# A change to a kernel

A Trainium2 kernel in raw Bass. Each change is traced through the code before it is run; then its result is given, and at the end why.

## The inputs

From the reference program:

~~~python
kernel_name = 'mk_flamingo_gated_d1_seqx_r2_9a1a53'
~~~

The reference program's inputs, by name, type and shape:

~~~text
x: float32 [8, 512, 512]
ctx_1024: float32 [8, 512, 512]
g_xattn: float32 [1]
g_ffn: float32 [1]
L0_xattn_w_sim: float32 [1536]
L0_xattn_b_sim: float32 [1]
L0_xattn_W_qv: float32 [2048, 512]
L0_xattn_b_qv: float32 [512]
L0_ffn_Wq: float32 [512, 512]
L0_ffn_Wk: float32 [512, 512]
L0_ffn_Ws: float32 [512, 40]
L0_ffn_Wd: float32 [512, 40]
L0_ffn_Wv: float32 [5, 512, 64]
L0_ffn_Wo: float32 [5, 64, 512]
~~~

## The kernel

This version passes the check below. Parts that the changes do not touch are left out, as marked.

~~~python
from contextlib import ExitStack
from dataclasses import dataclass
import concourse.bass as bass
from concourse import mybir
F32 = mybir.dt.float32
F32R = mybir.dt.float32r
I32 = mybir.dt.int32
BF16 = mybir.dt.bfloat16
ALU = mybir.AluOpType
ACT = mybir.ActivationFunctionType
AX_X = mybir.AxisListType.X
P = 128
EPS = 1e-5
PASSES = ((0, 0), (0, 1), (1, 0))
def mean_rstd(dve, part, stats, size, mean, work, rstd, done, count):
    both, diff, var, guess = work[:, 0:2], work[:, 2], work[:, 3], work[:, 4]
    def written(n):
        dve.wait_ge(done, count + n)
    if part == 0:
        by_kind = stats.rearrange("p t k -> p k t")
        dve.tensor_tensor(both, by_kind[:, 1:3], by_kind[:, 4:6], ALU.add).then_inc(done, 1)
        dve.tensor_tensor(diff, by_kind[:, 1], by_kind[:, 4], ALU.subtract).then_inc(done, 1)
    elif part == 1:
        written(2)
        dve.tensor_scalar(mean, both[:, 0], 0.5, None, ALU.mult).then_inc(done, 1)
        dve.tensor_scalar(var, both[:, 1], 1.0 / size, EPS, ALU.mult, ALU.add).then_inc(done, 1)
        dve.tensor_tensor(diff, diff, diff, ALU.mult).then_inc(done, 1)
    elif part == 2:
        written(5)
        dve.scalar_tensor_tensor(var, diff, 0.25, var, ALU.mult, ALU.add).then_inc(done, 1)
    elif part == 3:
        written(6)
        dve.tensor_scalar(guess.bitcast(I32), var.bitcast(I32), 1, None, ALU.logical_shift_right).then_inc(done, 1)
    elif part == 4:
        written(7)
        dve.tensor_scalar(rstd.bitcast(I32), guess.bitcast(I32), -1.0, float(0x5F3759DF), ALU.mult,
                          ALU.add).then_inc(done, 1)
    else:
        written(part + 3)
        if part % 3 == 2:
            dve.tensor_tensor(guess, rstd, rstd, ALU.mult).then_inc(done, 1)
        elif part % 3 == 0:
            dve.scalar_tensor_tensor(guess, guess, -0.5, var, ALU.mult, ALU.mult).then_inc(done, 1)
        else:
            dve.scalar_tensor_tensor(rstd, guess, 1.5, rstd, ALU.add, ALU.mult).then_inc(done, 1)
# ... lines 46 to 48 left out
class Both:
    ident: object
# ... lines 51 to 55 left out
    tmp: object
    c_t2: object
    c_2: object
    es_t2: object
# ... lines 60 to 75 left out
def cross_attention(nc, block, both, x, ctx, ctx_t, g_xattn, w_sim, w_sim_cols, b_sim, w_qv, b_qv, x1, w_vsd, wq, wk):
    B, T, D = x.shape
    NT, ND = T // P, D // P
    assert NT == ND == 4
    with ExitStack() as mem:
        def sb(name, shape, dt=F32):
            return mem.enter_context(nc.sbuf_tensor(name, shape, dt))
        def sem(name):
            return mem.enter_context(nc.semaphore(name))
        ident, x1_norm, x1_stats = both.ident, both.x1_norm, both.x1_stats
        stage, spare, x_sb, tmp = both.stage, both.spare, both.x_sb, both.tmp
# ... lines 87 to 89 left out
        w2_col, w3_col = w_cols[:, 1, :], w_cols[:, 2, :]
# ... lines 91 to 95 left out
        wh = sb("wh", [P, 2, ND, D], F32R)
        weh = sb("weh", [P, 2, ND, D], F32R)
        wec = sb("wec", [P, 2, ND, D], F32R)
        e_t = sb("e_t", [P, ND, T])
        e_t2 = sb("e_t2", [P, 2, ND, T], F32R)
        es_t2, c_t2, c_2 = both.es_t2, both.c_t2, both.c_2
        a_t2 = es_t2
# ... lines 103 to 126 left out
        ps_f = mem.enter_context(nc.psum_tensor("ps_f", [P, 2, D], F32))
        ps_s = mem.enter_context(nc.psum_tensor("ps_s", [P, 2, T], F32))
        ps_h = mem.enter_context(nc.psum_tensor("ps_h", [P, 2, T], F32))
        ps_t = mem.enter_context(nc.psum_tensor("ps_t", [P, 4, P], F32))
        ps_b = mem.enter_context(nc.psum_tensor("ps_b", [P, T], F32))
        cols_loaded = sem("cols_loaded")
        dots_loaded = sem("dots_loaded")
        bias_loaded = sem("bias_loaded")
        wh_loaded = sem("wh_loaded")
        weh_loaded = sem("weh_loaded")
# ... lines 137 to 153 left out
        stats_done = sem("stats_done")
# ... lines 155 to 160 left out
        et_ps = sem("et_ps")
        et_copied = sem("et_copied")
        es_ready = sem("es_ready")
        es_hi = sem("es_hi")
        es_lo = sem("es_lo")
# ... lines 166 to 184 left out
        wec_ready = sem("wec_ready")
        wec_hi = sem("wec_hi")
        wec_lo = sem("wec_lo")
# ... lines 188 to 195 left out
        def cast_hi(act, pair, k, operand):
            return act.activation(pair[:, 0, k, :], operand[:, k, :], ACT.Copy)
        def take_lo(eng, pair, k, operand):
            return eng.tensor_tensor(pair[:, 1, k, :], operand[:, k, :], pair[:, 0, k, :].bitcast(F32), ALU.subtract)
# ... lines 200 to 203 left out
        def ctx_source(eng, b, t, first):
            if first:
                eng.wait_ge(c0_loaded[t], 16)
                return weh_raw
# ... lines 208 to 215 left out
        e_sb = stage
        wh_raw, weh_raw = we_raw, wc_raw
        @block.sync
        def _(sp):
            def load_x(b, first=False, second=False):
                for t in range(NT):
                    if second:
                        sp.wait_ge(et_ps, t + 1)
                        sp.wait_ge(ew1_ready, t + 1)
                    elif not first:
                        sp.wait_ge(c_lo, b * NT - NT + t + 1)
                    sp.dma_start(stage[:, t, :], of(x_dram, b)[:, t, :]).then_inc(slot_loaded[t], 16)
            def load_ctx_t(b):
                for k in range(ND):
                    sp.wait_ge(et_ps, b * NT + k + 1)
# ... lines 231 to 239 left out
            def load_first_ctx():
                for t in range(NT):
                    sp.dma_start(weh_raw[:, t, :], of(c_dram, 0)[:, t, :]).then_inc(c0_loaded[t], 16)
# ... lines 243 to 260 left out
            sp.dma_start(w_cols[:], w_sim_cols).then_inc(cols_loaded, 16)
            load_first_ctx_t()
            sp.dma_start(w1_row[:], w_sim[0:D].partition_broadcast(P)).then_inc(dots_loaded, 16)
            sp.dma_start(bsim_col[:], b_sim.partition_broadcast(P)).then_inc(dots_loaded, 16)
# ... lines 265 to 267 left out
            sp.dma_start(wh_raw[:], w_blocks[1]).then_inc(wh_loaded, 16)
# ... lines 269 to 273 left out
            sp.dma_start(weh_raw[:], w_blocks[2]).then_inc(weh_loaded, 16)
# ... lines 275 to 283 left out
            sp.wait_ge(wec_ready, B * ND)
            sp.dma_start(we_raw[:, :, 0:w_vsd.shape[1]], w_vsd.rearrange("(k p) n -> p k n", p=P)).then_inc(both.wx_loaded, 16)
            sp.dma_start(wc_raw[:], wq.rearrange("(k p) n -> p k n", p=P)).then_inc(both.wq_loaded, 16)
            sp.wait_ge(wec_lo, B * ND)
            sp.dma_start(tmp[:], wk.rearrange("(k p) n -> p k n", p=P)).then_inc(both.wk_loaded, 16)
# ... lines 289 to 291 left out
        def _(pool):
            pool.memset(ident[:], 0.0).then_inc(ident_ready, 1)
            pool.memset(ones[:], 1.0).then_inc(ident_ready, 1)
            pool.wait_ge(ident_ready, 2)
            pool.affine_select(out=ident[:], in_=ident[:], compare_op=ALU.not_equal, fill=1.0, base=0,
                               pattern=[[-1, P]], channel_multiplier=1).then_inc(ident_ready, 1)
            def ctx_lo(b, first=False):
                for t in range(NT):
                    pool.wait_ge(c_hi, b * NT + t + 1)
                    take_lo(pool, c_2, t, weh_raw if first else stage).then_inc(c_lo, 1)
            def weight_lo(pair, raw, before, tiles):
                for k in tiles:
                    pool.wait_ge(w_hi, before + k + 1)
                    take_lo(pool, pair, k, raw).then_inc(w_lo, 1)
            def row_lo(b, k):
                pool.wait_ge(et_hi, b * ND + k + 1)
                take_lo(pool, e_t2, k, e_t).then_inc(et_lo, 1)
# ... lines 309 to 311 left out
            def scaled_lo(b, k):
                pool.wait_ge(eh_hi, b * ND + k + 1)
                take_lo(pool, eh_t2, k, tmp).then_inc(eh_lo, 1)
# ... lines 315 to 319 left out
            def add_bias(b, t):
# ... lines 321 to 323 left out
                pool.tensor_tensor(x_sb[:, t, :], x_sb[:, t, :], bias_row[:], ALU.add).then_inc(xb_ready, 1)
            pool.wait_ge(ew1_biased, 1)
            ctx_lo(0, True)
            weight_lo(wh, wh_raw, 0, (0, 1))
            pool.wait_ge(newton, 2 * ROOT_STEPS)
            weight_lo(wh, wh_raw, 0, (2, 3))
            weight_lo(weh, weh_raw, ND, range(ND))
# ... lines 331 to 336 stand in the diff
            ctx_lo(1)
            add_bias(0, NT - 1)
            rows_lo(1)
            with pool.Fori(0, B - 2) as b:
                rest(b + 1)
                ctx_lo(b + 2)
                add_bias(b + 1, NT - 1)
                rows_lo(b + 2)
            rest(B - 1)
            add_bias(B - 1, NT - 1)
            for k in range(ND):
                pool.wait_ge(both.wq_hi, k + 1)
# ... lines 349 to 367 stand in the diff
                for k in tiles:
                    cast_hi(act, pair, k, raw).then_inc(w_hi, 1)
            def rows_hi(b, tiles):
                for k in tiles:
                    act.activation(e_t2[:, 0, k, :], e_t[:, k, :], ACT.Copy).then_inc(et_hi, 1)
            def softmax_exp(b, t):
                act.wait_ge(nmax_ready, b * NT + t + 1)
                if t >= 2:
                    act.wait_ge(at_ps, b * NT + t - 1)
                act.activation(a_sb[:, t % 2, :], ps_s[:, t % 2, :], ACT.Exp, bias=nmax[:, t:t + 1],
                               accum_out=den[:, t:t + 1]).then_inc(a_exp, 1)
            def probs_hi(b, t):
                act.wait_ge(at_ps, b * NT + t + 1)
                act.activation(a_t2[:, 0, :, t * P:(t + 1) * P], ps_t[:], ACT.Copy).then_inc(at_hi, 1)
# ... lines 382 to 405 stand in the diff
                        softmax_exp(b, t)
                    if t:
                        probs_hi(b, t - 1)
            def attended(b, first, more):
                if not first:
                    act.wait_ge(feat_ps, b * NT)
                    rows_hi(b, range(ND))
                for k in range(ND):
                    act.wait_ge(ht_ps, b * ND + k + 1)
                    act.activation(h_t2[:, 0, k, :], ps_h[:, k % 2, :], ACT.Copy).then_inc(ht_hi, 1)
                    if k == 0:
                        act.wait_ge(b_dve, b * 6 + 4)
                        act.activation(bexp[:], mtot[:], ACT.Exp, bias=ngmax[:, 0:1],
                                       accum_out=bsum[:, 0:1]).then_inc(bexp_ready, 1)
                    act.wait_ge(eh_ready, b * ND + k + 1)
                    act.activation(eh_t2[:, 0, k, :], tmp[:, k, :], ACT.Copy).then_inc(eh_hi, 1)
                for k in range(ND):
                    act.wait_ge(wec_ready, b * ND + k + 1)
                    act.activation(wec[:, 0, k, :], tmp[:, k, :], ACT.Copy).then_inc(wec_hi, 1)
                    if more and k in (1, 2):
                        if k == 1:
                            act.wait_ge(hc_ready, b * ND + ND)
                            act.wait_ge(et_lo, b * ND + ND)
                        copy_e(b + 1, k - 1)
            def front(b):
                for t in range(2, NT):
                    copy_e(b, t)
                for k in range(ND):
# ... lines 434 to 452 stand in the diff
                front(b + 1)
                softmax(b + 1)
                attended(b + 1, False, True)
            front(B - 1)
            softmax(B - 1)
            attended(B - 1, False, False)
            act.wait_ge(ahead_loaded, 16)
            act.wait_ge(x1_newton, ROOT_STEPS + 1)
            for t in range(NT):
                act.activation(stage[:, t, :], stage[:, t, :], ACT.Identity, bias=x1_norm[:, 1, t:t + 1],
                               scale=x1_norm[:, 0, t:t + 1]).then_inc(both.y_act, 1)
            act.wait_ge(both.wx_loaded, 16)
            act.wait_ge(ht_ps, B * ND)
            for k in range(ND):
                act.activation(c_2[:, 0, k, 0:w_vsd.shape[1]], we_raw[:, k, 0:w_vsd.shape[1]], ACT.Copy).then_inc(
                    both.wx_hi, 1)
            for t in range(NT):
                act.wait_ge(both.yt_ps, t + 1)
                act.activation(es_t2[:, 0, :, t * P:(t + 1) * P], turned_y[t].rearrange("p (k t) -> p k t", k=ND),
                               ACT.Copy).then_inc(both.yt_hi, 1)
# ... lines 473 to 476 left out
        def _(dve):
            def row_stats(b, t, first=False):
                if first:
                    first_x_loaded(dve, t)
                else:
                    stage_loaded(dve, b, t, 0)
                dve.bn_stats(stats[:, t, :], stage[:, t, :]).then_inc(stats_done, 1)
            def root(b, part):
                if part == 0:
                    dve.wait_ge(stats_done, b * NT + NT)
                mean_rstd(dve, part, stats[:], D, mean[:], work[:], rstd[:], newton, b * ROOT_STEPS)
            def normalise_x(b, t):
                if t == 0:
                    dve.wait_ge(newton, b * ROOT_STEPS + ROOT_STEPS)
                dve.tensor_scalar(e_sb[:, t, :], e_sb[:, t, :], mean[:, t:t + 1], rstd[:, t:t + 1],
                                  ALU.subtract, ALU.mult).then_inc(e_ready, 1)
            def row_dot(b, t, products=junk):
                dve.wait_ge(e_ready, b * NT + t + 1)
                if t >= 2:
                    dve.wait_ge(ew1_ready, b * NT + t - 1)
                dve.tensor_tensor_reduce(out=products[:, t % 2, :], in0=e_sb[:, t, :], in1=w1_row[:], scale=1.0,
                                         scalar=0.0, op0=ALU.mult, op1=ALU.add,
                                         accum_out=ew1[:, t:t + 1]).then_inc(ew1_ready, 1)
# ... lines 500 to 513 stand in the diff
                bias_dots(b)
# ... lines 515 to 541 stand in the diff
                    nmax_ready, 1)
            def invert(b, t):
                dve.wait_ge(a_exp, b * NT + t + 1)
                dve.reciprocal(rden[:, t:t + 1], den[:, t:t + 1]).then_inc(rden_ready, 1)
            def normalise(b, t):
                invert(b, t)
                dve.wait_ge(rden_ready, b * NT + t + 1)
                dve.tensor_scalar(a_sb[:, t % 2, :], a_sb[:, t % 2, :], rden[:, t:t + 1], None,
                                  ALU.mult).then_inc(a_ready, 1)
            def probs_lo(b, t):
                dve.wait_ge(at_hi, b * NT + t + 1)
                dve.tensor_tensor(a_t2[:, 1, :, t * P:(t + 1) * P], ps_t[:],
                                  a_t2[:, 0, :, t * P:(t + 1) * P].bitcast(F32), ALU.subtract).then_inc(at_lo, 1)
            def row_totals(b):
                dve.wait_ge(nmax_ready, b * NT + NT)
                dve.wait_ge(ew1_biased, b + 1)
                dve.scalar_tensor_tensor(mtot[:], nmax[:], -1.0, ew1[:], ALU.mult, ALU.add).then_inc(b_dve, 1)
            def row_totals_max(b):
# ... lines 560 to 585 stand in the diff
                probs_lo(0, 3)
                row_totals_max(0)
                for part in range(5, ROOT_PARTS):
                    root(1, part)
            def softmax(b, more):
                stats_after = {0: (0, 1), 1: (2, 3)}
                root_after = {2: range(7), 3: range(7, ROOT_PARTS)}
                row_max(b, 0)
                row_max(b, 1)
                for t in range(NT):
                    normalise(b, t)
                    if 2 <= t + 1 < NT:
                        row_max(b, t + 1)
                    if t == NT - 1:
                        row_totals(b)
                    if more:
                        for t_next in stats_after.get(t, ()):
                            row_stats(b + 1, t_next)
                        for part in root_after.get(t, ()):
                            root(b + 1, part)
                    probs_lo(b, t)
                    if t == 0:
                        residual(b - 1, 2)
                    if t == 1:
                        x1_row_stats(b - 1, 2)
                row_totals_max(b)
            def row_share(b, k):
                dve.tensor_tensor_reduce(out=junk[:, k % 2, :], in0=e_t[:, k, :], in1=ps_b[:], scale=1.0, scalar=0.0,
                                         op0=ALU.mult, op1=ALU.add, accum_out=hc[:, k:k + 1]).then_inc(hc_ready, 1)
            def attended(b, first, more):
                dve.wait_ge(b_pe, b * 4 + 1)
                dve.tensor_reduce(gmax[:], ps_b[0:1, 0:P], AX_X, ALU.max, negate=True).then_inc(b_dve, 1)
                if not first:
                    residual(b - 1, NT - 1)
                    x1_row_stats(b - 1, NT - 1)
                for k in range(ND):
                    if k == 0:
                        dve.wait_ge(b_pe, b * 4 + 2)
                        dve.tensor_copy(ngmax[:], ps_b[:, 0:1]).then_inc(b_dve, 1)
                    elif k == 1:
                        dve.wait_ge(b_pe, b * 4 + 3)
                        dve.reciprocal(rtot[:], ps_b[:, 0:1]).then_inc(b_dve, 1)
                        dve.wait_ge(b_dve, b * 6 + 5)
                        dve.tensor_scalar(batt[:], bexp[:], rtot[:, 0:1], None, ALU.mult).then_inc(b_dve, 1)
                    dve.wait_ge(ht_hi, b * ND + k + 1)
                    dve.tensor_tensor(h_t2[:, 1, k, :], ps_h[:, k % 2, :], h_t2[:, 0, k, :].bitcast(F32),
                                      ALU.subtract).then_inc(ht_lo, 1)
                    dve.tensor_tensor(tmp[:, k, :], ps_h[:, k % 2, :], e_t[:, k, :], ALU.mult).then_inc(eh_ready, 1)
                    if more and k < ND - 1:
                        normalise_x(b + 1, k)
# ... lines 636 to 642 left out
                if more:
                    normalise_x(b + 1, ND - 1)
                dve.wait_ge(wraw_loaded, 2 * 16)
                for k in range(ND + 1):
                    if k < ND:
                        dve.wait_ge(hc_ready, b * ND + k + 1)
                        dve.wait_ge(eh_lo, b * ND + k + 1)
                        dve.scalar_tensor_tensor(tmp[:, k, :], wc_raw[:, k, :], hc[:, k:k + 1], we_raw[:, k, :],
                                                 ALU.mult, ALU.add).then_inc(wec_ready, 1)
                    if k:
                        dve.wait_ge(wec_hi, b * ND + k)
                        take_lo(dve, wec, k - 1, tmp).then_inc(wec_lo, 1)
# ... lines 655 to 657 left out
            def residual(b, t):
                dve.wait_ge(xb_ready, b * NT + t + 1)
                dve.wait_ge(feat_ps, b * NT + t + 1)
                dve.scalar_tensor_tensor(x_sb[:, t, :], ps_f[:, t % 2, :], gate[:, 0:1], x_sb[:, t, :],
                                         ALU.mult, ALU.add).then_inc(x1_ready, 1)
            def x1_row_stats(b, t):
                dve.wait_ge(x1_ready, b * NT + t + 1)
                dve.bn_stats(x1_stats[:, t, :], x_sb[:, t, :]).then_inc(x1_stats_done, 1)
            def keep_stats(b):
                dve.wait_ge(x1_stats_done, b * NT + NT)
                dve.tensor_scalar(all_stats[:, bass.ds(b * NT, NT), :], x1_stats[:], 1.0, None,
                                  ALU.mult).then_inc(all_stats_done, 1)
            for t in range(NT):
# ... lines 671 to 689 stand in the diff
            for part in range(ROOT_PARTS):
                mean_rstd(dve, part, all_stats[:], D, all_mean[:], all_work[:], x1_norm[:, 0, before], x1_newton, 0)
            dve.wait_ge(x1_newton, ROOT_STEPS)
            dve.scalar_tensor_tensor(x1_norm[:, 1, before], all_mean[:], -1.0, x1_norm[:, 0, before], ALU.mult,
                                     ALU.mult).then_inc(x1_newton, 1)
            for t in range(NT):
                residual(B - 1, t)
                x1_row_stats(B - 1, t)
                if t == 1:
                    for k in range(ND):
                        dve.wait_ge(both.wx_hi, k + 1)
                        dve.tensor_tensor(c_2[:, 1, k, 0:w_vsd.shape[1]], we_raw[:, k, 0:w_vsd.shape[1]],
                                          c_2[:, 0, k, 0:w_vsd.shape[1]].bitcast(F32), ALU.subtract).then_inc(both.wx_lo, 1)
                    for t_next in range(NT):
                        cols = slice(t_next * P, (t_next + 1) * P)
                        dve.wait_ge(both.yt_hi, t_next + 1)
                        dve.tensor_tensor(es_t2[:, 1, :, cols], turned_y[t_next].rearrange("p (k t) -> p k t", k=ND),
                                          es_t2[:, 0, :, cols].bitcast(F32), ALU.subtract).then_inc(both.yt_lo, 1)
        @block.tensor
        def _(pe):
            pe.wait_ge(ident_ready, 3)
            def product(out, left, right, start, stop, ready=None):
                n = 0
                for k in range(ND):
                    if ready:
                        ready(k)
                    for l, r in PASSES:
                        n += 1
# ... lines 718 to 743 stand in the diff
                last.then_inc(at_ps, 1)
            def attend(b, k):
                if k == 0:
                    pe.wait_ge(at_lo, b * NT + NT)
                    pe.wait_ge(c_lo, b * NT + NT)
                if k >= 2:
                    pe.wait_ge(eh_ready, b * ND + k - 1)
                product(ps_h[:, k % 2, :], lambda l, j: c_2[:, l, j, k * P:(k + 1) * P],
                        lambda r, j: a_t2[:, r, j, :], True, True).then_inc(ht_ps, 1)
            def row_weights(b, step):
                if step == 0:
                    pe.wait_ge(b_dve, b * 6 + 2)
                    pe.transpose(ps_b[0:1, 0:P], pmax[:], ident[:]).then_inc(b_pe, 1)
                elif step == 1:
                    pe.wait_ge(b_dve, b * 6 + 3)
                    pe.matmul(ps_b[:, 0:1], ones[0:1, :], gmax[:], start=True, stop=True).then_inc(b_pe, 1)
                elif step == 2:
                    pe.wait_ge(bexp_ready, b + 1)
                    pe.matmul(ps_b[:, 0:1], ones[:], bsum[:], start=True, stop=True).then_inc(b_pe, 1)
                else:
                    pe.wait_ge(b_dve, b * 6 + 6)
                    for t in range(NT):
                        last = pe.matmul(ps_b[:, t * P:(t + 1) * P], batt[:, t:t + 1].broadcast_to([P, P]), ident[:],
                                         start=True, stop=True)
                    last.then_inc(b_pe, 1)
            def feats(b, t, part):
                out = ps_f[:, t % 2, :]
                cols = slice(t * P, (t + 1) * P)
                if part == 0:
# ... lines 773 to 775 left out
                    product(out, lambda l, k: h_t2[:, l, k, cols], lambda r, k: wh[:, r, k, :], True, False,
                            lambda k: pe.wait_ge(ht_lo, b * ND + k + 1))
                elif part == 1:
                    pe.wait_ge(w_lo, 2 * ND)
                    product(out, lambda l, k: eh_t2[:, l, k, cols], lambda r, k: weh[:, r, k, :], False, False,
                            lambda k: pe.wait_ge(eh_lo, b * ND + k + 1))
                else:
                    pe.wait_ge(wec_lo, b * ND + ND)
                    pe.wait_ge(et_lo, b * ND + ND)
                    product(out, lambda l, k: e_t2[:, l, k, cols], lambda r, k: wec[:, r, k, :], False,
                            True).then_inc(feat_ps, 1)
            def turn_y(t):
# ... lines 788 to 790 left out
                for k in range(ND):
                    last = pe.transpose(turned_y[t][:, k * P:(k + 1) * P], stage[:, t, k * P:(k + 1) * P], ident[:])
                last.then_inc(both.yt_ps, 1)
            LAST_FEATS = [(2, 2), (3, 0), (3, 1), (3, 2)]
            def first_feats(b, more):
# ... lines 796 to 798 left out
                for n, (t, part) in enumerate([(0, 0), (1, 0), (0, 1), (1, 1), (0, 2), (1, 2)]):
                    feats(b, t, part)
                    if more:
                        for t_next in {0: (0,), 1: (1,), 2: (2, 3)}.get(n, ()):
                            turn_e(b + 1, t_next)
                for part in range(2):
                    feats(b, 2, part)
                    if not more:
# ... lines 807 to 823 stand in the diff
                softmax(b + 1, False)
            first_feats(B - 1, False)
            for t, part in LAST_FEATS:
                feats(B - 1, t, part)
def expert_attention(nc, block, both, x1, g_ffn, wk, wo, out):
    B, T, D = x1.shape
    NT, ND = T // P, D // P
# ... lines 831 to 879 left out
    with ExitStack() as mem:
        def sb(name, shape, dt=F32):
            return mem.enter_context(nc.sbuf_tensor(name, shape, dt))
        def sem(name):
            return mem.enter_context(nc.semaphore(name + "_2"))
        ident, x1_norm, x1_stats, stage, spare = both.ident, both.x1_norm, both.x1_stats, both.stage, both.spare
# ... lines 886 to 891 left out
        y_t2 = both.es_t2
# ... lines 893 to 902 left out
        probs = both.tmp
# ... lines 904 to 971 left out
        def own_rows(name, half, k):
            return slice(0, HALF if (name, half, k) == ("wo", 1, LAST) else P)
# ... lines 974 to 984 left out
        def take_weight_lo(eng, name, k):
            eng.wait_ge(w_hi[name], k + 1)
            eng.tensor_tensor(weight_tile(name, 1, k), passing(name, 1, k),
                              weights[name][own_rows(name, 1, k), 0, k, :].bitcast(F32),
                              ALU.subtract).then_inc(w_lo[name], 1)
        def head_rows(a):
            return slice(a * DH, a * DH + DH)
# ... lines 992 to 995 left out
        def _(sp):
# ... lines 997 to 1028 left out
        def _(pool):
# ... lines 1030 to 1036 left out
            def mix_values(b, p, first=False):
# ... lines 1038 to 1047 left out
                for e in range(E):
                    pool.tensor_tensor(v_tmp[:] if e else acc, xv[:, :, e, :].unsqueeze(2).broadcast_to(shape),
                                       pick[:, 0, e, :, 2 * p:2 * p + 2].unsqueeze(3).broadcast_to(shape),
                                       ALU.mult).then_inc(v_steps, 1)
                    pool.wait_ge(v_steps, count + 2 * e + (0 if e else 1))
                    if e:
                        pool.tensor_tensor(acc, acc, v_tmp[:], ALU.add).then_inc(v_steps, 1)
                        pool.wait_ge(v_steps, count + 2 * e + 1)
            def mix_sums(b, p):
                for h in (2 * p, 2 * p + 1):
                    if h:
# ... lines 1059 to 1062 left out
                        pool.tensor_tensor(zv, zv, z_tmp[:, h % 2], ALU.add).then_inc(z_pool, 1)
# ... lines 1064 to 1076 left out
        def _(act):
            def take_weights(name):
                for k in range(weights[name].shape[2]):
                    if name == "wo":
                        act.wait_ge(wo_loaded[k], 32 if k == LAST else 16)
                    elif k == 0:
                        act.wait_ge(both.wk_loaded, 16)
                    act.activation(weight_tile(name, 0, k), passing(name, 0, k), ACT.Copy).then_inc(w_hi[name], 1)
            def normalise(b, tiles):
                act.wait_ge(norm_ready, b)
                act.wait_ge(x1_loaded, b * 16)
                for t in tiles:
                    act.activation(stage[:, t, :], stage[:, t, :], ACT.Identity, bias=norm[:, 1, t:t + 1],
                                   scale=norm[:, 0, t:t + 1]).then_inc(y_act, 1)
            def scores_exp(b, n, first):
# ... lines 1092 to 1095 left out
                act.activation(probs[:, n % BANKS, :], ps_s[:, n % BANKS, :], ACT.Exp, bias=nmax[:, n:n + 1],
                               accum_out=den[:, h, t:t + 1]).then_inc(p_exp, 1)
            def probs_copy(b, n, first):
# ... lines 1099 to 1102 left out
                act.activation(pt[:, h % 4, :, t * P:(t + 1) * P],
                               ps_s[:, n % BANKS, :].rearrange("p (k t) -> p k t", k=NT), ACT.Copy).then_inc(pt_ready, 1)
            def out_copy(b, p, first):
# ... lines 1106 to 1108 left out
                act.activation(o_t[:], ps_o[:], ACT.Copy).then_inc(o_ready, 1)
            def part_hi(b, name, n, first):
                ps = ps_r[:, bank_of((name, n)), :]
                if name == "turn_y":
# ... lines 1113 to 1115 left out
                    act.activation(y_t2[:, 0, :, n * P:(n + 1) * P], ps.rearrange("p (k t) -> p k t", k=ND),
                                   ACT.Copy).then_inc(yt_hi, 1)
                elif name == "experts":
# ... lines 1119 to 1122 left out
                    act.activation(logits[:, :, :, n * H:(n + 1) * H],
                                   ps[:, NV:NX].rearrange("p (s h e) -> p s e h", s=2, h=H),
                                   ACT.Copy).then_inc(logits_ready, 1)
                    act.activation(xv[:, n], ps[:, 0:NV].rearrange("p (e k) -> p e k", e=E),
                                   ACT.Copy).then_inc(xv_ready, 1)
                elif name == "q":
                    act.wait_ge(q_ps, b * PAIRS + n + 1)
                    act.activation(q2[:, n % 2, 0, :], ps, ACT.Copy, scale=SCALE).then_inc(q_hi, 1)
                elif name == "k":
                    act.wait_ge(k_ps, b * PAIRS + n + 1)
                    act.activation(k2[:, n % 2, 0, :], ps, ACT.Copy).then_inc(k_hi, 1)
                elif name == "turn_z":
                    act.wait_ge(zt_ps, b * KZ + n + 1)
                    act.activation(z_t2[:, int(n == LAST), n, :], ps, ACT.Copy).then_inc(zt_hi, 1)
            def copy_last(b):
                act.wait_ge(z_ready, b * 2 + 2)
                act.activation(z_all[:, :, NV:KZ * P], z_all[:, :, NV - HALF:NV], ACT.Copy).then_inc(z_copied, 1)
            def step(b, n, place, first=False):
                if place == SCORES:
                    if n in OUT_AT:
                        out_copy(b, OUT_AT.index(n), first)
                    if n == NORMALISE_AT and not first:
                        normalise(b, (0, 1))
# ... lines 1146 to 1148 left out
                elif place == BEFORE:
# ... lines 1150 to 1152 left out
                    if n == 0:
                        act.wait_ge(logits_ready, b * NT + NT)
                        act.activation(sig[:], logits[:, 0], ACT.Exp, scale=-1.0).then_inc(sig_exp, 1)
                elif place == TURNS:
# ... lines 1157 to 1159 left out
                elif place == BEHIND:
                    if n == NORMALISE_AT and not first:
                        normalise(b, (2, 3))
# ... lines 1163 to 1186 left out
        def _(dve):
            def last_norm(part):
                last = slice((B - 1) * NT, B * NT)
                if part < ROOT_PARTS:
                    mean_rstd(dve, part, x1_stats[:], D, last_mean[:], last_work[:], x1_norm[:, 0, last], last_newton, 0)
                else:
                    dve.wait_ge(last_newton, ROOT_STEPS)
                    dve.scalar_tensor_tensor(x1_norm[:, 1, last], last_mean[:], -1.0, x1_norm[:, 0, last], ALU.mult,
                                             ALU.mult).then_inc(last_newton, 1)
            def take_norm(b):
                dve.wait_ge(last_newton, ROOT_STEPS + 1)
                dve.wait_ge(y_act, b * NT)
                dve.tensor_scalar(norm[:], x1_norm[:, :, bass.ds(b * NT, NT)], 1.0, None, ALU.mult).then_inc(norm_ready, 1)
            def row_max(b, n):
                dve.wait_ge(s_ready, b * STEPS + n + 1)
                dve.tensor_reduce(nmax[:, n:n + 1], ps_s[:, n % BANKS, :], AX_X, ALU.max, negate=True).then_inc(nmax_ready, 1)
            def mix_product(b, h):
# ... lines 1204 to 1212 left out
                dve.tensor_tensor(out, ps[:, :, a, :].unsqueeze(2).broadcast_to(shape),
                                  coef[:, h].unsqueeze(3).broadcast_to(shape), ALU.mult).then_inc(z_dve, 1)
            def mix_sum(b, h):
# ... lines 1216 to 1221 left out
                dve.tensor_tensor(zv, zv, z_tmp[:, h % 2], ALU.add).then_inc(z_ready, 1)
# ... lines 1223 to 1226 left out
            def coefficients(b, p):
# ... lines 1228 to 1231 left out
                dve.tensor_tensor(coef[:, heads], pick[:, 1, :, :, heads].rearrange("p e t h -> p h t e"),
                                  rden[:, heads, :].unsqueeze(3).broadcast_to([P, 2, NT, E]),
                                  ALU.mult).then_inc(coef_ready, 1)
            def part_lo(b, name, n):
                ps = ps_r[:, bank_of((name, n)), :]
                if name == "turn_y":
                    cols = slice(n * P, (n + 1) * P)
                    dve.wait_ge(yt_hi, b * NT + n + 1)
                    dve.tensor_tensor(y_t2[:, 1, :, cols], ps.rearrange("p (k t) -> p k t", k=ND),
                                      y_t2[:, 0, :, cols].bitcast(F32), ALU.subtract).then_inc(yt_lo, 1)
                elif name == "q":
                    dve.wait_ge(q_hi, b * PAIRS + n + 1)
                    dve.scalar_tensor_tensor(q2[:, n % 2, 1, :], ps, SCALE, q2[:, n % 2, 0, :].bitcast(F32), ALU.mult,
                                             ALU.subtract).then_inc(q_lo, 1)
# ... lines 1246 to 1281 left out
            def invert(b):
                dve.wait_ge(gates, b * GATES + 4)
                dve.reciprocal(sig[:], sig[:]).then_inc(gates, 1)
# ... lines 1285 to 1351 left out
        def _(pe):
# ... lines 1353 to 1438 left out
            def scores(b, n, first):
                p, t = n // PAIR, n % PAIR // 2
                if n % PAIR == 0:
                    pe.wait_ge(q_lo, b * PAIRS + p + 1)
                    pe.wait_ge(k_lo, b * PAIRS + p + 1)
                if n >= BANKS or not first:
                    pe.wait_ge(pt_ready, b * STEPS + n + 2 - BANKS)
                for m, (l, r) in enumerate(PASSES):
                    for a in range(2):
                        end = pe.matmul(ps_s[:, (n + a) % BANKS, :], q2[head_rows(a), p % 2, l, t * P:(t + 1) * P],
                                        k2[head_rows(a), p % 2, r, :], start=m == 0, stop=m == len(PASSES) - 1)
                        if m == len(PASSES) - 1:
                            end.then_inc(s_ready, 1)
# ... lines 1452 to 1488 left out
def program(nc, x, ctx, ctx_t, g_xattn, g_ffn, w_sim, w_sim_cols, b_sim, w_qv, b_qv, wq, wk, w_vsd, wo, x1, out):
    B, T, D = x.shape
    NT, ND = T // P, D // P
    with ExitStack() as mem:
        def sb(name, shape, dt=F32):
            return mem.enter_context(nc.sbuf_tensor(name, shape, dt))
        def sem(name):
            return mem.enter_context(nc.semaphore(name))
        both = Both(
            ident=sb("ident", [P, P]), x1_norm=sb("x1_norm", [P, 2, B * NT]), x1_stats=sb("x1_stats", [P, NT, 6]),
            x_sb=sb("x_sb", [P, NT, D]), stage=sb("stage", [P, NT, D]), spare=sb("spare", [P, 2, ND, D]),
            tmp=sb("tmp", [P, ND, T]), c_t2=sb("c_t2", [P, 2, ND, T], F32R), c_2=sb("c_2", [P, 2, NT, D], F32R),
            es_t2=sb("es_t2", [P, 2, ND, T], F32R), feat_ps=sem("feat_ps"), hc_ready=sem("hc_ready"),
# ... lines 1502 to 1508 left out
def kernel(x, ctx_1024, g_xattn, g_ffn, L0_xattn_w_sim, L0_xattn_b_sim, L0_xattn_W_qv, L0_xattn_b_qv,
# ... lines 1510 to 1515 left out
    D = x.shape[2]
# ... lines 1517 to 1544 left out
~~~

## The check

Each version is built for the chip and then run in the instruction-level simulator with its race detector on. The run must end, and the outputs must be finite and agree with the reference within bounds. A version can fail by a data race, a semaphore race, a deadlock, NaN or inf, wrong values, a read of memory that it has not written, or a refusal by the build. The simulator fills memory that was never written with NaN and refuses most reads of bytes that still belong to an earlier tile.

## Change 1, to the kernel above

~~~diff
--- before.py
+++ after.py
@@ -331,6 +331,7 @@
             for k in range(ND):
                 scaled_lo(0, k)
                 row_lo(0, k)
+            pool.wait_ge(wec_ready, ND)
             add_bias(0, 0)
             add_bias(0, 1)
             add_bias(0, 2)
@@ -349,19 +350,30 @@
                 take_lo(pool, c_t2, k, wc_raw).then_inc(both.wq_lo, 1)
         def turned_e(t):
             return ps_s[:, 0, :].rearrange("p (k t) -> p k t", k=ND) if t % 2 else ps_t[:]
+        first_turned = [ps_t[:]] + [bank.rearrange("p (k t) -> p k t", k=ND)
+                                    for bank in (ps_f[:, 0, :], ps_f[:, 1, :], ps_h[:, 0, :])]
         turned_y = [ps_h[:, 0, :], ps_s[:, 0, :], ps_s[:, 1, :], ps_t[:].rearrange("p k t -> p (k t)")]
         @block.scalar
         def _(act):
-            def copy_e(b, t):
+            def copy_e(b, t, first=False):
                 act.wait_ge(et_ps, b * NT + t + 1)
-                act.activation(e_t[:, :, t * P:(t + 1) * P], turned_e(t), ACT.Copy).then_inc(et_copied, 1)
+                act.activation(e_t[:, :, t * P:(t + 1) * P], first_turned[t] if first else turned_e(t),
+                               ACT.Copy).then_inc(et_copied, 1)
+            def first_scaled_hi(t):
+                act.wait_ge(et_ps, t + 1)
+                if t == 0:
+                    act.wait_ge(cols_loaded, 16)
+                for k in range(ND):
+                    last = act.activation(es_t2[:, 0, k, t * P:(t + 1) * P], first_turned[t][:, k, :], ACT.Identity,
+                                          bias=w2_col[:, k:k + 1], scale=w3_col[:, k:k + 1])
+                last.then_inc(es_hi, 1)
             def ctx_t_hi(b, k, first):
                 cast_hi(act, c_t2, k, ctx_t_source(act, b, k, first)).then_inc(ct_hi, 1)
             def scaled_e_hi(b, k):
                 act.wait_ge(es_ready, b * ND + k + 1)
                 act.activation(es_t2[:, 0, k, :], tmp[:, k, :], ACT.Copy).then_inc(es_hi, 1)
-            def ctx_hi(b, first):
-                for t in range(NT):
+            def ctx_hi(b, first, tiles=range(NT)):
+                for t in tiles:
                     cast_hi(act, c_2, t, ctx_source(act, b, t, first)).then_inc(c_hi, 1)
             def weights_hi(pair, raw, loaded, tiles):
                 act.wait_ge(loaded, 16)
@@ -382,24 +394,6 @@
             def normalise(b, t):
                 act.wait_ge(rden_ready, b * NT + t + 1)
                 act.activation(a_sb[:, t % 2, :], a_sb[:, t % 2, :], ACT.Copy, scale=rden[:, t:t + 1]).then_inc(a_ready, 1)
-            def first_softmax():
-                softmax_exp(0, 0)
-                normalise(0, 0)
-                weights_hi(wh, wh_raw, wh_loaded, (0, 1))
-                probs_hi(0, 0)
-                softmax_exp(0, 1)
-                normalise(0, 1)
-                weights_hi(wh, wh_raw, wh_loaded, (2, 3))
-                probs_hi(0, 1)
-                softmax_exp(0, 2)
-                normalise(0, 2)
-                rows_hi(0, (0, 1))
-                probs_hi(0, 2)
-                softmax_exp(0, 3)
-                normalise(0, 3)
-                rows_hi(0, (2, 3))
-                probs_hi(0, 3)
-                weights_hi(weh, weh_raw, weh_loaded, range(ND))
             def softmax(b):
                 for t in range(NT + 1):
                     if t < NT:
@@ -434,19 +428,40 @@
                     ctx_t_hi(b, k, False)
                     scaled_e_hi(b, k)
                 ctx_hi(b, False)
-            def first_front():
+            def first_softmax():
                 for k in range(ND):
                     ctx_t_hi(0, k, True)
-                for t in range(NT):
-                    copy_e(0, t)
-                for k in range(ND):
-                    scaled_e_hi(0, k)
+                first_scaled_hi(0)
+                first_scaled_hi(1)
+                copy_e(0, 0, True)
+                copy_e(0, 1, True)
+                first_scaled_hi(2)
+                softmax_exp(0, 0)
+                first_scaled_hi(3)
+                normalise(0, 0)
+                ctx_hi(0, True, (0,))
+                probs_hi(0, 0)
+                softmax_exp(0, 1)
+                normalise(0, 1)
+                copy_e(0, 2, True)
+                copy_e(0, 3, True)
+                ctx_hi(0, True, (1,))
+                probs_hi(0, 1)
+                softmax_exp(0, 2)
+                normalise(0, 2)
+                ctx_hi(0, True, (2, 3))
+                probs_hi(0, 2)
+                softmax_exp(0, 3)
+                normalise(0, 3)
+                weights_hi(wh, wh_raw, wh_loaded, (0,))
+                probs_hi(0, 3)
+                weights_hi(wh, wh_raw, wh_loaded, (1, 2, 3))
+                rows_hi(0, range(ND))
                 act.wait_ge(bias_loaded, 2 * 16)
                 act.activation(gate[:], gate_raw[:], ACT.Tanh).then_inc(gate_ready, 1)
                 act.wait_ge(gate_ready, 1)
                 act.activation(bias_row[:], bias_row[:], ACT.Copy, scale=gate[:, 0:1]).then_inc(bias_ready, 1)
-                ctx_hi(0, True)
-            first_front()
+                weights_hi(weh, weh_raw, weh_loaded, range(ND))
             first_softmax()
             attended(0, True, True)
             with act.Fori(0, B - 2) as b:
@@ -500,14 +515,27 @@
             def ctx_t_lo(b, k, first):
                 dve.wait_ge(ct_hi, b * ND + k + 1)
                 take_lo(dve, c_t2, k, x_sb if first else stage).then_inc(ct_lo, 1)
-            def scaled_e(b, k, first):
-                if not first:
-                    dve.wait_ge(wec_lo, b * ND - ND + k + 1)
+            def scaled_e(b, k):
+                dve.wait_ge(wec_lo, b * ND - ND + k + 1)
                 dve.tensor_scalar(tmp[:, k, :], e_t[:, k, :], w3_col[:, k:k + 1], w2_col[:, k:k + 1],
                                   ALU.mult, ALU.add).then_inc(es_ready, 1)
             def scaled_e_lo(b, k):
                 dve.wait_ge(es_hi, b * ND + k + 1)
                 take_lo(dve, es_t2, k, tmp).then_inc(es_lo, 1)
+            def first_scaled(t):
+                dve.wait_ge(et_ps, t + 1)
+                if t == 0:
+                    dve.wait_ge(cols_loaded, 16)
+                for k in range(ND):
+                    last = dve.tensor_scalar(tmp[:, k, t * P:(t + 1) * P], first_turned[t][:, k, :], w3_col[:, k:k + 1],
+                                             w2_col[:, k:k + 1], ALU.mult, ALU.add)
+                last.then_inc(es_ready, 1)
+            def first_scaled_lo(t):
+                cols = slice(t * P, (t + 1) * P)
+                dve.wait_ge(es_ready, t + 1)
+                dve.wait_ge(es_hi, t + 1)
+                dve.tensor_tensor(es_t2[:, 1, :, cols], tmp[:, :, cols], es_t2[:, 0, :, cols].bitcast(F32),
+                                  ALU.subtract).then_inc(es_lo, 1)
             def row_dots(b):
                 for t in range(NT):
                     row_dot(b, t)
@@ -515,27 +543,20 @@
             def bias_dots(b):
                 dve.wait_ge(ew1_ready, b * NT + NT)
                 dve.tensor_scalar(ew1[:], ew1[:], bsim_col[:, 0:1], None, ALU.add).then_inc(ew1_biased, 1)
-            def front(b, first):
-                if not first:
-                    row_dots(b)
+            def front(b):
+                row_dots(b)
                 dve.wait_ge(et_copied, b * NT + NT)
-                if first:
-                    dve.wait_ge(cols_loaded, 16)
-                scaled_e(b, 0, first)
+                scaled_e(b, 0)
                 for k in range(ND):
                     if k + 1 < ND:
-                        scaled_e(b, k + 1, first)
-                    if not first:
-                        ctx_t_lo(b, k, False)
-                    elif k < 2:
-                        ctx_t_lo(b, k + 2, True)
+                        scaled_e(b, k + 1)
+                    ctx_t_lo(b, k, False)
                     scaled_e_lo(b, k)
-                    if k == 0 and not first:
+                    if k == 0:
                         residual(b - 1, 0)
-                if not first:
-                    residual(b - 1, 1)
-                    x1_row_stats(b - 1, 0)
-                    x1_row_stats(b - 1, 1)
+                residual(b - 1, 1)
+                x1_row_stats(b - 1, 0)
+                x1_row_stats(b - 1, 1)
             def row_max(b, t):
                 dve.wait_ge(s_ready, b * NT + t + 1)
                 dve.tensor_reduce(nmax[:, t:t + 1], ps_s[:, t % 2, :], AX_X, ALU.max, negate=True).then_inc(
@@ -560,26 +581,43 @@
                 dve.wait_ge(b_dve, b * 6 + 1)
                 dve.reduce_max(pmax[:], mtot[:], AX_X).then_inc(b_dve, 1)
             def first_softmax():
+                normalise_x(0, 0)
+                normalise_x(0, 1)
+                ctx_t_lo(0, 0, True)
+                first_scaled(0)
+                ctx_t_lo(0, 1, True)
+                first_scaled_lo(0)
+                normalise_x(0, 2)
+                ctx_t_lo(0, 2, True)
+                ctx_t_lo(0, 3, True)
+                normalise_x(0, 3)
+                first_scaled(1)
+                first_scaled_lo(1)
+                row_max(0, 0)
+                first_scaled(2)
+                first_scaled_lo(2)
+                invert(0, 0)
+                first_scaled(3)
+                first_scaled_lo(3)
+                row_max(0, 1)
+                dve.wait_ge(dots_loaded, 2 * 16)
                 row_dot(0, 0, x_sb)
-                row_max(0, 0)
+                probs_lo(0, 0)
+                invert(0, 1)
                 row_dot(0, 1, x_sb)
-                invert(0, 0)
                 row_dot(0, 2, x_sb)
+                row_max(0, 2)
                 row_dot(0, 3, x_sb)
                 bias_dots(0)
-                row_max(0, 1)
-                probs_lo(0, 0)
-                invert(0, 1)
-                row_stats(1, 0)
-                row_max(0, 2)
-                row_stats(1, 1)
                 probs_lo(0, 1)
                 invert(0, 2)
-                row_stats(1, 2)
+                row_stats(1, 0)
                 row_max(0, 3)
-                row_stats(1, 3)
+                row_stats(1, 1)
                 probs_lo(0, 2)
                 invert(0, 3)
+                row_stats(1, 2)
+                row_stats(1, 3)
                 row_totals(0)
                 for part in range(5):
                     root(1, part)
@@ -671,19 +709,13 @@
                 row_stats(0, t, True)
             for part in range(ROOT_PARTS):
                 root(0, part)
-            for t in range(NT):
-                normalise_x(0, t)
-            for k in range(2):
-                ctx_t_lo(0, k, True)
-            front(0, True)
-            dve.wait_ge(dots_loaded, 2 * 16)
             first_softmax()
             attended(0, True, True)
             with dve.Fori(0, B - 2) as b:
-                front(b + 1, False)
+                front(b + 1)
                 softmax(b + 1, True)
                 attended(b + 1, False, True)
-            front(B - 1, False)
+            front(B - 1)
             softmax(B - 1, False)
             attended(B - 1, False, False)
             before = slice(0, (B - 1) * NT)
@@ -718,26 +750,35 @@
                         last = pe.matmul(out, left(l, k), right(r, k), start=start and n == 1,
                                          stop=stop and n == ND * len(PASSES))
                 return last
-            def turn_e(b, t):
+            def fill(times):
+                for _ in range(times):
+                    pe.transpose(ps_b[:, 0:P], ident[:], ident[:])
+            def turn_e(b, t, first=False):
                 pe.wait_ge(e_ready, b * NT + t + 1)
-                if t >= 2:
+                if t >= 2 and not first:
                     pe.wait_ge(et_copied, b * NT + t - 1)
+                turned = first_turned[t] if first else turned_e(t)
                 for k in range(ND):
-                    last = pe.transpose(turned_e(t)[:, k, :], e_sb[:, t, k * P:(k + 1) * P], ident[:])
+                    last = pe.transpose(turned[:, k, :], e_sb[:, t, k * P:(k + 1) * P], ident[:])
                 last.then_inc(et_ps, 1)
-            def scores(b, t):
+            def scores(b, t, first=False):
                 def ready(k):
-                    pe.wait_ge(es_lo, b * ND + k + 1)
+                    if not first:
+                        pe.wait_ge(es_lo, b * ND + k + 1)
                     pe.wait_ge(ct_lo, b * ND + k + 1)
+                if first:
+                    pe.wait_ge(es_lo, t + 1)
                 if t >= 2:
                     pe.wait_ge(a_exp, b * NT + t - 1)
                 product(ps_s[:, t % 2, :], lambda l, k: es_t2[:, l, k, t * P:(t + 1) * P],
                         lambda r, k: c_t2[:, r, k, :], True, True, ready if t == 0 else None).then_inc(s_ready, 1)
-            def turn_a(b, t):
+            def turn_a(b, t, first):
                 pe.wait_ge(a_ready, b * NT + t + 1)
-                if t == 0:
+                if first:
+                    pe.wait_ge(et_copied, t + 1)
+                elif t == 0:
                     pe.wait_ge(et_copied, b * NT + NT)
-                else:
+                if t:
                     pe.wait_ge(at_lo, b * NT + t)
                 for k in range(NT):
                     last = pe.transpose(ps_t[:, k, :], a_sb[:, t % 2, k * P:(k + 1) * P], ident[:])
@@ -807,17 +848,27 @@
                         turn_y(2 * part)
                         turn_y(2 * part + 1)
             def softmax(b, first):
-                scores(b, 0)
+                scores(b, 0, first)
+                if first:
+                    turn_e(0, 2, True)
+                    turn_e(0, 3, True)
                 for t in range(NT):
                     if t + 1 < NT:
-                        scores(b, t + 1)
+                        scores(b, t + 1, first)
                     if not first and t != 1:
                         feats(b - 1, *LAST_FEATS[max(t - 1, 0)])
-                    turn_a(b, t)
-                if not first:
+                    if first and t == NT - 1:
+                        fill(16)
+                    turn_a(b, t, first)
+                if first:
+                    fill(9)
+                else:
                     feats(b - 1, *LAST_FEATS[-1])
-            for t in range(NT):
-                turn_e(0, t)
+            pe.wait_ge(stats_done, 3)
+            fill(18)
+            turn_e(0, 0, True)
+            turn_e(0, 1, True)
+            fill(12)
             softmax(0, True)
             with pe.Fori(0, B - 1) as b:
                 first_feats(b, True)
~~~

### Trace

1. The hunks, in order.
- Pool gains `pool.wait_ge(wec_ready, ND)` before `add_bias(0, 0)`.
- `first_turned` maps batch 0's turned tiles to `ps_t`, `ps_f[0]`, `ps_f[1]` and `ps_h[0]`. `copy_e` takes `first`. `first_scaled_hi` writes `es_t2[:, 0]` from PSUM. `ctx_hi` takes `tiles`.
- The scalar engine's `first_front` and `first_softmax` merge.
- The vector engine gains `first_scaled` and `first_scaled_lo`. `front` loses its first branch. `first_softmax` is reordered.
- The tensor engine gains `fill` into `ps_b`, new destinations in `turn_e`, and a per-tile `es_lo` wait in `scores`. `turn_a` waits on `et_copied` per tile.

2. Could the pool wait hang? `wec_ready` reaches 4 in the vector engine's `attended(0)`, which needs `eh_lo` 1 to 4. Those come from `scaled_lo(0, k)`, ahead of the new wait. The scalar engine's `wec` loop at k=1 needs `et_lo` 4, from `row_lo(0, k)`, also ahead. Its `copy_e(1, 0)` needs `et_ps` 5, given by `turn_e(1, 0)` after `feats(0, 0, 0)`. The weight work that feats and `wraw_loaded` depend on precedes the wait on Pool. No printed producer lies behind it.

3. Counts for batch 0. `first_scaled_hi`, `first_scaled` and `first_scaled_lo` run for t=0..3, each with one increment, so `es_hi`, `es_ready` and `es_lo` end at 4. Batch 1 waits at `b * ND + k + 1` = 5 to 8, consistent. `et_copied`, `c_hi` and `ct_hi` end at 4. `w_hi` sees wh tile 0, then 1 to 3, then weh 5 to 8, which is the order Pool waits in.

4. Start by hand. The tensor engine waits `stats_done` 3 and fills after `ident_ready` 3, so `ident` is written. `turn_e(0, 0)` and `(0, 1)` need `e_ready` 1 and 2, issued first on the vector engine. `et_ps` becomes 2. `scores(0, 0)` needs `ct_lo` 1 to 4 and `es_lo` 1. The vector engine gives `ct_lo` 1, runs `first_scaled(0)`, gives `ct_lo` 2, runs `first_scaled_lo(0)` after `es_hi` 1, then gives `ct_lo` 3 and 4. None of this needs `et_ps` 3. `turn_e(0, 2)` and `(0, 3)` follow the first scores; the scalar engine reaches its `et_ps` 3 wait only after both early copies.

5. Middle trips. `row_max(0, 0)` has `s_ready` 1, and `softmax_exp(0, 0)` gives `a_exp` 1. `first_scaled_hi(3)` precedes `normalise(0, 0)`, so the vector engine's `first_scaled_lo(3)`, placed after `invert(0, 0)`, gets `es_hi` 4. `row_max(0, 1)` needs `es_lo` 2. `probs_lo(0, 0)` needs `at_hi` 1: `a_ready` 1 and `et_copied` 1 free `turn_a(0, 0)`. `row_max(0, 2)` needs `scores(0, 2)`, with `a_exp` 1 and `es_lo` 3. `invert(0, 2)` comes before `row_stats(1, 0)`, so `ctx_hi` (2, 3) can run and `c_lo` can reach 4 even if the input queue asks for that before batch 1's x. The queue's left-out lines (269 to 283) are not decided here. `turn_a(0, 3)` needs `at_lo` 3, from `probs_lo(0, 2)`. No cycle appears.

6. Are the borrowed banks free when reused? `ps_t`: `turn_a(0, 0)` follows `et_copied` 1, which covers the scalar reads, and `es_lo` 1, which covers the vector read. `ps_f` and `ps_h[0]`: `turn_a(0, 3)` waits `et_copied` 4 and `scores(0, 3)` waits `es_lo` 4, both before `attend` and `feats` write. Both readers are covered.

7. `a_t2 = es_t2`. Does `probs_hi(0, t)` overwrite scaled rows too early? It needs `at_ps` t+1, issued after `scores(0, t)`, the only product reading column block t; other blocks are disjoint. `probs_lo` follows `at_hi`. Ordered.

8. `rows_hi(0, range(ND))` reads `e_t` on the engine that wrote it, with no direct `et_copied` wait. The preceding `probs_hi(0, 3)` waits `at_ps` 4, and `turn_a(0, 3)` waited `et_copied` 4. The completion chain closes the question.

9. Values. The scalar engine computes `w3*e + w2` into an F32R high part. The vector engine computes the same expression in F32 and subtracts the high part, so a last-bit difference between engines goes into the low part. `cols_loaded` is waited on by both engines.
In `first_scaled` only the fourth operation increments. The Trainium skill's PSUM page calls the vector and scalar queues strict FIFO, and `first_scaled_lo` waits `es_ready`.

10. Moved reads. The four `ctx_t_lo` calls precede `row_dot(0, 0, x_sb)`, with `row_max(0, 0)`'s wait for `s_ready` 1 between, which follows `ct_lo` 4 through `scores(0, 0)`; `ct_hi` 4 puts the scalar reads of `x_sb` before it. Stage reload waits `et_ps` and `ew1_ready`. `dots_loaded` precedes the first dot. `fill` writes `ps_b[:, 0:P]`, 128 F32 columns from F32 operands; nothing reads it before `row_weights` overwrites it on the same engine.

11. Do two engines share a bank at once? `first_scaled_hi(0)` and `first_scaled(0)` both wait `et_ps` 1 and `cols_loaded` 16, and both read `ps_t` on all 128 partitions. `copy_e(0, 0)` may overlap too; `ps_f` and `ps_h[0]` repeat the pattern. No semaphore orders the pair. The Trainium skill's PSUM page says two engines reading one bank and quadrant together raise a collision on the chip, with wrong reads. So this is a real hardware hazard. Neither access writes, so there is no conflicting order of bytes; it fails here only if the simulator's detector counts two readers as a conflict. The printed lines do not decide that.

12. Weighing. Counts, deadlock paths, aliases and bank reuse close. The riskiest access is the pair of unordered reads of `ps_t`. Against the later overwrite, `es_lo` and `et_copied` close it; against each other nothing does. With no write in the pair, a data-race detector is somewhat more likely to accept it. The forecast is a pass, with a PSUM bank conflict as the main alternative.

Verdict before the run: it passes the check (chance of passing: 62 in 100).

### Result

The version failed with a data race.

~~~text
PsumBankConflict: PSUM bank conflict (core 0): DVE READ(ps_t) and the earlier Activation READ(ps_t) both use PSUM bank 6, partitions 0-31, and nothing orders them: the earlier instruction is Activation instruction #5 and engine DVE is only synchronized with Activation instructions through #1.
Prior Instruction I-437 : ACT Activation wait:S[cols_loaded]>=16 out=[dt.float32r@es_t2_set:[[4096, 128], [1, 128]]] in=[dt.float32@ps_t_set:[[512, 128], [1, 128]], dt.float32@w_cols_set+4:[[12, 128], [1, 1]], dt.float32@w_cols_set+8:[[12, 128], [1, 1]], 0] func=ActivationFunctionType.Identity 
Current Instruction I-817 : DVE TensorScalarPtr wait:S[cols_loaded]>=16 out=[dt.float32@tmp_set:[[2048, 128], [1, 128]]] in=[dt.float32@ps_t_set:[[512, 128], [1, 128]], dt.float32@w_cols_set+8:[[12, 128], [1, 1]], dt.float32@w_cols_set+4:[[12, 128], [1, 1]]] op0=AluOpType.mult reverse0=False op1=AluOpType.add reverse1=False apply_transpose=False is_tensor_scalar_addr=False is_scalar_tensor_tensor=False is_tensor_tensor_scan=False negate_second_output=False 
~~~

## Trying a fix

Step 11 found this: PSUM bank 6 is `ps_t`; I-437 is the first activation of `first_scaled_hi(0)`, I-817 the first operation of `first_scaled(0)`. Scalar, vector, then `copy_e` order must be supplied for all four borrowed banks, using `es_hi` and `es_ready`.

~~~diff
--- before.py
+++ after.py
@@ -358,4 +358,6 @@
             def copy_e(b, t, first=False):
                 act.wait_ge(et_ps, b * NT + t + 1)
+                if first:
+                    act.wait_ge(es_ready, t + 1)
                 act.activation(e_t[:, :, t * P:(t + 1) * P], first_turned[t] if first else turned_e(t),
                                ACT.Copy).then_inc(et_copied, 1)
@@ -525,4 +527,5 @@
             def first_scaled(t):
                 dve.wait_ge(et_ps, t + 1)
+                dve.wait_ge(es_hi, t + 1)
                 if t == 0:
                     dve.wait_ge(cols_loaded, 16)
~~~

Each borrowed bank is now read by `first_scaled_hi(t)`, `first_scaled(t)` and `copy_e(0, t, True)` in turn. Both counts rise once per tile. The new risk is a cycle, but `first_scaled(1)` needs no early copy, and `first_scaled(3)` needs only `es_hi` 4 and `a_exp` 1, both issued before `copy_e(0, 2, True)`. Later ownership of the banks already closes through `es_lo` and `et_copied`. What remains is a hidden fault around left-out load lines. Chance of passing: 85 in 100.

The patched version passed the check.

The run confirms that no PSUM bank conflict remains in the check; the patched version was not run on a chip. It cures the fault for all four borrowed banks, without showing either wait to be enough alone. It gives up the overlap of the two engines' reads of one tile. The forecast's "needs only `es_hi` 4 and `a_exp` 1" is false: `first_scaled(3)` also waits `et_ps` 4, and `row_max(0, 0)` before it waits `s_ready` 1.

## Why change 1 failed

The rule that decides the case is in the result's message and in the Trainium skill's PSUM page: two engines may not use one bank and quadrant unordered, even when both only read.

Before change 1, `scaled_e` read `e_t` in SBUF after `et_copied`, so only the scalar engine read these turned tiles in PSUM.

A chip would be exposed: the page reports wrong data from such reads, and `et_ps` releases both engines.

The trace in hindsight. Step 11 found the exact pair and left its outcome open: "The printed lines do not decide that." The check does not name PSUM bank conflicts, but the page that the step cites includes reads against reads, which pointed to a failure. Step 12 went wrong: it took a race to need a write, called a detector "somewhat more likely to accept it" and forecast a pass.

Step 11 was right that `ps_f` and `ps_h[0]` repeat the pattern and that `copy_e(0, 0)` may overlap; the patched version orders both. Step 6 checked each bank only against its later overwrite; the two readers were not checked against each other until step 11. The counts in steps 3 to 5 agree with the printed code.

To carry over. When a change lets a second engine read a PSUM bank in a quadrant that another engine also reads, look for a wait, direct or through a chain of waits, that orders the two readers themselves. A shared wait on the producer, here `et_ps`, does not order them, and read against read in one bank and quadrant counts as a conflict.
